# A change to a kernel

A Trainium2 kernel in raw Bass. Each change is traced through the code before it is run; then its result is given, and at the end why.

## The inputs

From the reference program:

~~~python
kernel_name = 'mk_metaformer_d1_conv_nchw256_r4_6d8907'
~~~

The reference program's inputs, by name, type and shape:

~~~text
x: float32 [32, 64, 56, 56]
L0_conv_move1_bias: float32 [64]
L0_conv_w3: float32 [64, 64, 3, 3]
L0_conv_bn1_gamma: float32 [64]
L0_conv_bn1_beta: float32 [64]
L0_conv_bn1_mean: float32 [64]
L0_conv_bn1_var: float32 [64]
L0_conv_prelu1_move: float32 [64]
L0_conv_prelu1_slope: float32 [64]
L0_conv_prelu1_bias: float32 [64]
L0_conv_move2_bias: float32 [64]
L0_conv_w_pw: float32 [64, 64, 1, 1]
L0_conv_bn2_gamma: float32 [64]
L0_conv_bn2_beta: float32 [64]
L0_conv_bn2_mean: float32 [64]
L0_conv_bn2_var: float32 [64]
L0_conv_prelu2_move: float32 [64]
L0_conv_prelu2_slope: float32 [64]
L0_conv_prelu2_bias: float32 [64]
L0_ffn_gate_w: float32 [64, 8]
L0_ffn_gate_b: float32 [8]
L0_ffn_w1: float32 [8, 64, 256]
L0_ffn_b1: float32 [8, 256]
L0_ffn_w2: float32 [8, 256, 64]
L0_ffn_b2: float32 [8, 64]
~~~

## The kernel

This version passes the check below. Parts that the changes do not touch are left out, as marked.

~~~python
import concourse.bass as bass
from concourse import mybir
from contextlib import ExitStack
def metaformer_kernel(nc, x, move1, w3, g1, be1, mu1, va1, pm1, ps1, pb1, move2, w_pw,
                      g2, be2, mu2, va2, pm2, ps2, pb2, gate_w, gate_b, w1, b1, w2, b2, out):
    fp32, bf16 = mybir.dt.float32, mybir.dt.bfloat16
    i32, u32 = mybir.dt.int32, mybir.dt.uint32
    ALU, ACT, AX = mybir.AluOpType, mybir.ActivationFunctionType, mybir.AxisListType
    ds = bass.ds
    IMAGES, C, H, W = x.shape
    E, _, F = w1.shape
    HW = H * W
    PAIRS = IMAGES // 2
    P = 2 * C
# ... lines 15 to 17 left out
    NCH = H // CHUNK_ROWS
    CW = CHUNK_ROWS * W
    TILES = -(-HW // P)
    LAST = HW - (TILES - 1) * P
    SLOTS = 2 * TILES
    assert 2 * LAST == P
    GROUP = 4
    RGROUP = 3
    NG = -(-TILES // RGROUP)
    ME = 2 * E
    GW = P + 2 * E
    HP, WP = H + 2, W + 2
    TAPS = 9
    XBUF, ZBUF = 4, 3
    GATE, TOKEN, KIND = C, C + 1, C + 2
    UNIT = C + 3
    PLACE = 4
    WIDE = 3 * C
    SUPER = 256
    SUB = SUPER // P
    TP = TOKENS // 2
    GROUPS = E * (E + 1) // 2
# ... lines 40 to 44 left out
    PACK = 1 << (HW + SUPER).bit_length()
    MID = 128
    assert NSUP - MID <= 256 and PACK * NSUP < 1 << 24
    HC = F // C
# ... lines 49 to 52 left out
    STRIDE = 12
    LOAD_AT, STORE_AFTER, ADD_AT, LAG = 63, 19, 62, 13
# ... lines 55 to 60 left out
    PIECES = (13, 12)
    assert sum(PIECES) == TILES and PIECES[0] * GROUPS + GROUPS <= 512
    FILL_ROW, OPEN_ROW = 32, 64
    KROWS = OPEN_ROW + 1
    piece_at = [sum(PIECES[:q]) for q in range(len(PIECES))]
    NPIECE = len(PIECES)
# ... lines 67 to 83 left out
    PJ = 28
    PP = HW // PJ
# ... lines 86 to 88 left out
    with ctx:
        def sb(name, shape, dt=fp32):
            return ctx.enter_context(nc.sbuf_tensor(name, shape, dt))
        def sem(name):
            return ctx.enter_context(nc.semaphore(name))
# ... lines 94 to 103 left out
        X = sb("X", [P, XBUF * HW])
# ... lines 105 to 120 left out
        var2, r0, ra, rb, rst = (sb(n, [P, SLOTS]) for n in ("var2", "r0", "ra", "rb", "rst"))
        mx, imin, ssum, prob, posn = (
            sb(n, [P, SLOTS]) for n in ("mx", "imin", "ssum", "prob", "posn"))
        rowid, newid, part, own, smaller, larger, swapped, group = (
            sb(n, [P, TILES]) for n in ("rowid", "newid", "part", "own", "smaller", "larger", "swapped", "group"))
        rowi, parti, owni = (sb(n, [P, TILES], i32) for n in ("rowi", "parti", "owni"))
        onegroup = sb("onegroup", [P, TILES, GROUPS], bf16)
        rowsel2 = sb("rowsel2", [P, PIECES[0], GROUPS])
        onenew = sb("onenew", [P, TILES, GROUPS], bf16)
        tile_tot2 = sb("tile_tot2", [KROWS, GROUPS], bf16)
        fill, opened, grown, upto, jump, every = (
            sb(n, [P, GROUPS]) for n in ("fill", "opened", "grown", "upto", "jump", "every"))
        addi = sb("addi", [P, GROUPS], i32)
        newb = sb("newb", [P, GROUPS], bf16)
        used = sb("used", [P, 1])
# ... lines 136 to 139 left out
        rowsel = sb("rowsel", [P, SLOTS, E])
        onehot = sb("onehot", [P, SLOTS, E], bf16)
        tile_tot = sb("tile_tot", [SLOTS, E], bf16)
        idx = sb("idx", [P, 2, TILES], u32)
        base = sb("base", [P, E])
        tokf = sb("tokf", [P, TILES])
# ... lines 146 to 151 left out
        ones = sb("ones", [P, P], bf16)
        earlier = sb("earlier", [SLOTS, SLOTS], bf16)
# ... lines 154 to 156 left out
        at_tile = sb("at_tile", [P, 2 * TILES - 1], bf16)
        gw2 = sb("gw2", [P, E])
        gb = sb("gb", [P, E])
        WB = sb("WB", [P, TAPS + 1, P], bf16)
        W3 = part_of(X2, P, C * TAPS)
        ABSW = part_of(X2, P, C * TAPS)
        SW = part_of(X2, P, TAPS + 1, P)
# ... lines 164 to 167 left out
        NPAR = len(PARAMS)
        PROWS = NPAR + E * HC + E
# ... lines 170 to 174 left out
        RTH = RT.rearrange("p r j (h w) -> p r j h w", h=2)
        XT = part_of(X, P, 2, SUPER)
        HB = part_of(X, P, 2, HC, SUPER)
        WR = part_of(X, P, RING, WCOLS)
        YS = part_of(X, P, 2, SUPER)
# ... lines 180 to 187 left out
        RX = ROWS[:].rearrange("p a k r -> p (a k r)")
        kinds = part_of(N2S, 1, NSUP)
        bank = [ctx.enter_context(nc.psum_tensor(f"bank{n}", [P, 512], fp32)) for n in range(8)]
        CEN, VARP, CONV, PW, SPREAD, PRE = bank[0], bank[1], bank[2:4], bank[4], bank[5], bank[7]
        second = [g > 0 and group_slot[g] == group_slot[g - 1] for g in range(NG)]
        ROWP = [PRE if second[g] else bank[6] for g in range(NG)]
        TOT0, SUM0 = SLOTS * E, SLOTS * E + E
        TOT2, SUM2 = SUM0 + E, PIECES[0] * GROUPS
# ... lines 196 to 236 left out
        s_rs = sem("row_std")
        s_sh = sem("logits_shifted")
        s_ex = sem("exponentials")
        s_oh = sem("onehot_ready")
# ... lines 241 to 247 stand in the diff
        s_t2 = sem("group_tile_totals")
        s_t2c = sem("group_totals_copied")
        s_pq = sem("group_prefix_ready")
        s_pv = sem("group_prefix_read")
        s_x2s = [sem(f"block_stored_{j}") for j in range(NCH)]
        s_rr = sem("rows_routed")
        s_sl = sem("rows_scaled")
# ... lines 255 to 277 left out
        s_past = sem("waits_passed")
        s_out = [sem("out_even_stored"), sem("out_odd_stored")]
        block = ctx.enter_context(nc.Block())
# ... lines 281 to 287 stand in the diff
            if isinstance(count, int) and count <= 0:
                return
            eng.wait_ge(s, count)
# ... lines 291 to 302 left out
        class Pair:
            def __init__(self, n, odd):
                self.n, self.odd = n, odd
            def x(self, c=0, width=HW):
                return ds((self.n % XBUF) * HW + c, width)
            def z(self, c=0, width=CW):
                return ds((self.n % ZBUF) * HW + c, width)
        def software_pipeline(eng, stage, constants=None):
            def run(i, odd):
# ... lines 312 to 318 stand in the diff
            for i in range(-1, 4):
                run(i, i % 2)
            with eng.Fori(0, PAIRS // 2 - 3) as n:
                run(n * 2 + 4, 0)
                run(n * 2 + 5, 1)
            for i in range(PAIRS - 2, PAIRS + 1):
                run(i, i % 2)
        def hidden(q):
            return (bank[2][:, 0:SUPER], bank[3][:, 0:SUPER], bank[2][:, SUPER:2 * SUPER], bank[4][:, 0:SUPER])[q]
        def image_bank(odd, g):
            return bank[1] if (odd + g) % 2 == 0 else bank[6]
        def units(p):
            return ROWS[:, p.odd].rearrange("p k (u w) -> p k u w", w=UNIT)
# ... lines 332 to 342 left out
        def _(pool):
# ... lines 344 to 349 left out
            for t, v in ((ident, 0.0), (pick_var, 0.0), (pick_bc, 0.0), (upper, 1.0), (ones, 1.0),
                         (earlier, 1.0), (PAD, 0.0), (row_weights, 0.0), (at_tile, 0.0), (earlier2, 0.0)):
# ... lines 352 to 356 left out
            step(pool.affine_select(out=ident[:], in_=ident[:], compare_op=ALU.not_equal, fill=1.0,
                                    base=0, pattern=[[-1, P]], channel_multiplier=1))
            step(pool.affine_select(out=center[:], in_=center[:], compare_op=ALU.not_equal, fill=1.0 - 1.0 / C,
                                    base=0, pattern=[[-1, P]], channel_multiplier=1))
            step(pool.affine_select(out=upper[:], in_=upper[:], compare_op=ALU.is_ge, fill=0.0,
                                    base=0, pattern=[[1, P]], channel_multiplier=-1))
            step(pool.affine_select(out=earlier[:], in_=earlier[:], compare_op=ALU.is_gt, fill=0.0,
                                    base=0, pattern=[[1, SLOTS]], channel_multiplier=-1))
            for h in range(2):
                part = pick_var[h * C:h * C + C]
# ... lines 367 to 383 left out
            step(pool.affine_select(out=earlier2[0:TILES, :], in_=earlier2[0:TILES, :], compare_op=ALU.is_gt, fill=0.0,
                                    base=0, pattern=[[1, TILES]], channel_multiplier=-1))
            step(pool.iota(SPARES[:].rearrange("p r j -> p (r j)"), pattern=[[PLACE * P, RING * SUB]], base=0,
                           channel_multiplier=PLACE, allow_small_or_imprecise_dtypes=True))
# ... lines 388 to 390 left out
            for h in range(2):
                b = slice(h * C, h * C + C)
                first, last = biases[b, :, :, h], par[b, NPAR + E * HC:PROWS]
                for e in range(E):
                    g, m, k = slice(group_at[e], group_at[e + 1]), E - e, 3 * (h * E + e)
                    pool.tensor_copy(BB[b, g, 0:KT], first[:, e:e + 1, :].to_broadcast([C, m, KT])).then_inc(s_bb, 1)
# ... lines 397 to 399 left out
                    pool.tensor_copy(BB[b, g, 2 * KT], last[:, e:E] if h else last[:, e:e + 1].to_broadcast([C, m])).then_inc(s_bb, 1)
                    pool.wait_ge(s_bb, k + 3)
            def add_block(p, j):
                wait_apart(pool, s_q2, p.n * NCH + j + 1)
                wait_apart(pool, s_x2s[j], p.n * 16)
                old = next(g for g in range(NG) if last_chunk[g] >= j and (g + 1) * RGROUP * P >= (j + 1) * CW
                           or g == NG - 1)
                wait(pool, s_tr, (p.n - 1) * NG + old + 1)
                pool.tensor_tensor(X2[:, j * CW:(j + 1) * CW], Z[:, p.z(j * CW)], X[:, p.x(j * CW, CW)],
                                   ALU.add).then_inc(s_x2, 1)
            def scatter_tiles(p, first, end):
                for k in range(first, end):
                    m = P if k < TILES - 1 else LAST
                    pool.indirect_dma_start(
                        rows, bass.IndirectOffsetOnAxis(ap=idx[0:m, p.odd, k:k + 1], axis=0),
                        ROWS[0:m, p.odd, k, :], None).then_inc(s_sc[p.odd][k // RGROUP], 16)
            def one_pass(con, rou, sca):
                for c in range(NCH):
# ... lines 418 to 429 stand in the diff
            for i in range(4):
                run(i, i % 2)
            with pool.Fori(0, PAIRS // 2 - 2) as n_i:
                run(n_i * 2 + 4, 0)
                run(n_i * 2 + 5, 1)
            for i in range(PAIRS, PAIRS + 2):
# ... lines 436 to 445 left out
        def _(sp):
            def load(p):
                sp.dma_start(X[:, p.x()], x_v[ds(p.n, 1)].rearrange("a p m -> (a p) m")).then_inc(s_x[p.odd], 16)
            load(Pair(0, 0))
# ... lines 450 to 457 left out
            sp.dma_start(gb[:, :], gate_b.rearrange("(a e) -> a e", a=1).to_broadcast([P, E])).then_inc(s_gate, 16)
            def load_block(q, odd):
                if isinstance(q, int) and q == 0:
                    for j in range(NCH):
                        sp.wait_ge(s_x2s[j], 16 * PAIRS)
                sp.dma_start(RX[:, odd * HW:odd * HW + HW], x2d[ds(q, 1)].rearrange("a p m -> (a p) m")).then_inc(s_rx[odd], 16)
# ... lines 464 to 477 left out
            def group_weights(e):
                g, m = slice(group_at[e], group_at[e + 1]), E - e
                sp.dma_start(wtab[g, 0:C, 0:F], w1[e:e + 1].to_broadcast([m, C, F])).then_inc(s_wtab, 16)
                sp.dma_start(wtab[g, C:P, 0:F], w1[e:E]).then_inc(s_wtab, 16)
                for t in range(KT):
                    rest = w2[e:E, t * P:(t + 1) * P, :]
                    for h, part in ((0, rest[0:1].to_broadcast([m, P, C])), (1, rest)):
                        at = W2_AT + (h * KT + t) * C
                        sp.dma_start(wtab[g, :, at:at + C], part).then_inc(s_wtab, 16)
# ... lines 487 to 501 left out
            for k in range(2):
                for g in range(NG):
                    sp.wait_ge(s_sc[k][g], 16 * scatters[g] * (PAIRS // 2))
            first_rows = row_pairs[0:NSUP * SUPER, :].rearrange("(b r) c -> r c b", r=SUPER)
            sp.dma_start(kinds[:, :], first_rows[0, KIND:KIND + 1, :], allow_slow_non_contiguous=True).then_inc(s_kind, 16)
            def load_rows(k, u):
                sp.dma_start(RT[:, u], row_pairs[ds(k * SUPER, SUPER), :].rearrange("(p j) c -> p j c", j=SUB)).then_inc(s_rt[u], 16)
# ... lines 509 to 515 left out
            def results_back(q, odd):
                last = LOAD_AT - LAG + odd * STRIDE
                for u in range(RING):
                    wait_apart(sp, s_back[u], (q - odd) * (SIDE * 16 * SUB // RING // 2) + ((last - u) // RING + 1) * (16 * SUB))
# ... lines 520 to 534 left out
            def store3(q, odd):
                wait(sp, s_c3, NG3 * (q + 1))
                sp.dma_start(out_v[ds(q, 1)].rearrange("a p m -> (a p) m"),
                             RX[:, odd * HW:odd * HW + HW]).then_inc(s_out[odd], 16)
# ... lines 539 to 564 left out
            for k in range(2):
                sp.wait_ge(s_out[k], 16 * PAIRS // 2)
        @block.tensor
        def _(pe):
            mm = nc.tensor.matmul
            pe.wait_ge(s_fill, FILLS)
            def parameters():
                pe.wait_ge(s_setstep, 1)
                nc.tensor.transpose(PRE[0:P, 0:PROWS], prow[:, :], ident[0:PROWS, 0:PROWS]).then_inc(s_setp, 1)
            def sign_weights():
                pe.wait_ge(s_gate, 48)
                mm(PW[:, GATE_AT:GATE_AT + E], center[:, :], gw2[:, :], start=True, stop=True)
                pe.wait_ge(s_sgn, 4)
                for t0 in range(0, TAPS + 1, GROUP):
                    bk = (CONV[0], CONV[1], PW)[t0 // GROUP]
                    for t in range(t0, min(t0 + GROUP, TAPS + 1)):
                        last = nc.tensor.transpose(bk[:, (t - t0) * P:(t - t0 + 1) * P], SW[:, t, :], ident[:, :])
                    last.then_inc(s_setp, 1)
            def bias_row():
                pe.wait_ge(s_gw, 1)
                mm(PRE[0:KROWS, 0:GW], col(CB).to_broadcast([P, KROWS]), row_weights[:, :],
                   start=True, stop=True).then_inc(s_setp, 1)
            def center_chunk(cen, c, alone):
                wait(pe, s_sq, cen.n * NCH + c - alone)
                mm(centered(c, alone)[:, 0:CW], center[:, :], X[:, cen.x(c * CW, CW)],
# ... lines 590 to 596 left out
            def group_piece(p, q):
                n, k0 = PIECES[q], piece_at[q]
                pe.wait_ge(s_t2c, p.n + 1)
                wait(pe, s_pv, p.n * NPIECE + q)
                if q == 0:
                    mm(PRE[:, SUM2:SUM2 + GROUPS], ones[0:TILES, :], tile_tot2[0:TILES, :], start=True, stop=True)
                mm(PRE[:, 0:n * GROUPS], upper[:, :], onegroup[:, k0:k0 + n, :].rearrange("p k g -> p (k g)"),
                   start=True, stop=False)
                for k in range(n):
                    last = mm(PRE[:, k * GROUPS:(k + 1) * GROUPS],
# ... lines 607 to 613 stand in the diff
                    norm, jn = (nor, c - 1) if c else (con, NCH - 1)
                    for_rows, rows_slot = (con, c) if c >= 2 else (rou, c + NCH)
                    if cen and c == 0:
                        wait(pe, s_x[cen.odd], (cen.n - cen.odd) * 8 + 16)
                        center_chunk(cen, 0, alone)
                    if con:
                        wait(pe, s_s1, con.n * NCH + min(c + 2, NCH))
                        wait(pe, s_z1, con.n * NCH + c - 1)
                        for t in range(TAPS):
                            dy, dx = t // 3, t % 3
                            last = mm(CONV[(con.odd + c) % 2][:, 0:CW], WB[:, t, :],
# ... lines 625 to 643 stand in the diff
                        wait(pe, s_xn, norm.n * NCH + jn)
                        mm(SPREAD[:, 0:CW], pick_bc[:, jn, :], RSTD1[:, :], start=True, stop=True).then_inc(s_bc, 1)
                    if late:
                        pe.wait_ge(s_s2, late.n * NCH + j + 1)
                        wait(pe, s_z2, late.n * NCH + j)
                        mm(PW[:, 0:CW], WB[:, TAPS, :], S2[:, (late.odd + j) % 2, :], start=True, stop=True).then_inc(s_pw, 1)
                    if for_rows:
                        for g in range(NG):
                            if group_slot[g] != rows_slot:
                                continue
# ... lines 654 to 660 stand in the diff
                                pe.wait_ge(s_br, 1)
                            m = len(group_tiles[g])
                            mm(ROWP[g][:, 0:m * GW], ones[0:KROWS, :], biasrow[:, 0:m, :].rearrange("p k w -> p (k w)"),
                               start=True, stop=False)
                            for k in group_tiles[g]:
                                at = k % RGROUP * GW
                                last = mm(ROWP[g][:, at:at + GW], X2[:, k * P:(k + 1) * P],
# ... lines 668 to 675 stand in the diff
                           start=True, stop=False)
                        by_expert = PRE[:, 0:SLOTS * E].rearrange("p (s e) -> p e s", e=E)
                        for e in range(E):
                            last = mm(by_expert[:, e, :], tile_tot[:, e:e + 1].to_broadcast([SLOTS, P]), earlier[:, :],
                                      start=False, stop=e == E - 1)
                        last.then_inc(s_pf, 1)
                    if cen:
                        if c < NCH - 1:
                            center_chunk(cen, c + 1, alone)
                        pe.wait_ge(s_sq, cen.n * NCH + c + 1)
                        if c == 0:
# ... lines 687 to 693 stand in the diff
            def super_pass(k, ring, t=True, l1=True, l2=True, back=True):
                if t:
                    u = (ring + 1) % RING
                    wait(pe, s_rt[u], (k + 1 - u) * (32 // RING) + 32)
                    wait_apart(pe, s_xt, k + 1)
                    for d in range(SUB):
                        for h in range(2):
                            last = mm(PT[h * C:h * C + C, d * P:(d + 1) * P], RTH[:, u, d, h, 0:C], ident[:, :],
                                      start=True, stop=True)
                    last.then_inc(s_pt, 1)
                if l1:
# ... lines 705 to 707 left out
                    for q in range(HC):
                        b = slice(q % 2 * C, q % 2 * C + C)
                        mm(hidden(q), WR[b, ring, q // 2 * P:(q // 2 + 1) * P], XT[b, ring % 2, :],
                           start=True, stop=True).then_inc(s_h, 1)
                if l2:
# ... lines 713 to 716 left out
                    for q in range(HC):
                        h = q % 2
                        at = W2_AT + (h * KT + q // 2) * C
                        last = mm(YT[h * C:h * C + C, 0:SUPER], WR[:, b, at:at + C], HB[:, b % 2, q, :],
                                  start=q < 2, stop=q >= HC - 2)
                    last.then_inc(s_y, 1)
                if back:
# ... lines 724 to 726 left out
                    for d in range(SUB):
                        last = nc.tensor.transpose(YB[:, d * P:(d + 1) * P], YS[:, b, d * P:(d + 1) * P], ident[:, :])
                    last.then_inc(s_yb, 1)
# ... lines 730 to 732 left out
            def image_group(q, odd, g):
# ... lines 734 to 736 left out
                for j in range(GROUP):
                    t = (g * GROUP + j) * P
                    last = nc.tensor.transpose(image_bank(odd, g)[:, j * PP:(j + 1) * PP], T3(odd)[:, t:t + P], ident[0:PP, 0:PP])
                last.then_inc(s_t3, 1)
# ... lines 741 to 756 left out
            for q in range(2 * ROUNDS, PAIRS):
# ... lines 758 to 760 left out
        def _(act):
            A = nc.scalar.activation
# ... lines 763 to 767 left out
            A(ABSP[:, :], WPW[:, :], ACT.Abs).then_inc(s_absw, 1)
            act.wait_ge(s_zero, 1)
            for h in range(2):
# ... lines 771 to 777 stand in the diff
                    for_rows, rows_slot = (con, c) if c >= 2 else (rou, c + NCH)
                    if nor and c == 0:
                        act.wait_ge(s_v1, nor.n + 1)
                        A(RA1[:, :], VAR1[:, :], ACT.Abs_reciprocal_sqrt).then_inc(s_sd1, 1)
                    if cen:
                        act.wait_ge(s_cen, cen.n * NCH + c + 1)
                        wait_apart(act, s_x2, (cen.n - ZBUF) * NCH + c + 1)
                        src = centered(c, not (nor or con))[:, 0:CW]
                        A(Z[:, cen.z(c * CW)], src, ACT.Copy).then_inc(s_xc, 1)
                        wait(act, s_vp, cen.n * NCH + c - 1)
                        A(SQ[:, (cen.odd + c) % 2, :], src, ACT.Square).then_inc(s_sq, 1)
                        if not (nor or con) and c == 2:
                            act.wait_ge(s_setstep, VAR_STEP)
                            A(col(TS, 2), col(TA, 2), ACT.Abs_reciprocal_sqrt).then_inc(s_setsd, 1)
                    if nor and c == 0:
                        wait_apart(act, s_sd1, nor.n + 1)
                        A(RB1[:, :], RA1[:, :], ACT.Square).then_inc(s_nw, 1)
                    if con:
                        wait_apart(act, s_z1, con.n * NCH + c + 1)
                        A(N1[:, c % 2, :], Z[:, con.z(c * CW)], ACT.Relu, bias=col(NB1P), scale=-1.0).then_inc(s_n1, 1)
# ... lines 798 to 806 left out
                    if con:
                        wait_apart(act, s_q1, con.n * NCH + c + 1)
                        A(S2[:, (con.odd + c) % 2, :], Z[:, con.z(c * CW)], ACT.Sign, bias=col(SG2)).then_inc(s_s2, 1)
                    if rou and c == 2:
                        act.wait_ge(s_rv, rou.n + 1)
                        A(r0[:, :], var2[:, :], ACT.Abs_reciprocal_sqrt).then_inc(s_rs, 1)
# ... lines 813 to 820 stand in the diff
                        for g in range(NG):
                            if group_slot[g] != rows_slot:
                                continue
# ... lines 824 to 831 left out
                            A(units(for_rows)[:, g * RGROUP:g * RGROUP + n, 0:2, 0:C],
# ... lines 833 to 835 left out
            software_pipeline(act, one_pass, s_const)
            PT, YT = bank[0], bank[5]
            def super_pass(k, ring, t=True, h=True, y=True, wide=True):
                if t:
# ... lines 840 to 842 left out
                    A(XT[:, b, :], PT[:, 0:SUPER], ACT.Copy).then_inc(s_xt, 1)
                if h:
                    wait(act, s_y, k - 1)
                    for q in (1, 0, 2):
                        wait(act, s_h, HC * k + (2 if q == 1 else HC - 1))
                        at = B1_AT + q % 2 * KT + q // 2
                        last = A(HB[:, ring % 2, q, :], hidden(q), ACT.Relu, bias=WR[:, ring, at:at + 1])
                    last.then_inc(s_ha, 1)
# ... lines 851 to 870 left out
        def _(dve):
# ... lines 872 to 930 left out
            rest, low = part16(rowsel), part16(cand)
            dve.wait_ge(s_setp, 5)
            step(V.memset(biasrow[:], 0.0))
            step(V.tensor_copy(high, PRE[0:KROWS, 0:GW]))
            step(V.tensor_tensor(rest, PRE[0:KROWS, 0:GW], high, ALU.subtract))
            step(V.tensor_copy(middle, rest))
            step(V.tensor_tensor(low, rest, middle, ALU.subtract))
            for r, piece in ((0, high), (FILL_ROW, middle), (OPEN_ROW, low)):
                step(V.tensor_copy(biasrow[r:r + 1], piece[r:r + 1].unsqueeze(1).to_broadcast([1, RGROUP, GW])))
            dve.sem_inc(s_br, 1)
            over = lambda ap, m: ap.unsqueeze(1).to_broadcast([P, SLOTS, m])
            spread = lambda ap: ap.unsqueeze(2).to_broadcast([P, SLOTS, E])
            images = lambda ap: ap.rearrange("p (h k) -> p k h", h=2)
            def route(p, c):
                r = [ROUTE_AT[c]]
                def op(ins, s=None):
                    if s is not None:
                        ins.then_inc(s, 1)
                        return
                    r[0] += 1
                    ins.then_inc(s_route, 1)
                    wait(dve, s_route, p.n * NROUTE + r[0])
# ... lines 953 to 955 left out
                if c == 1:
# ... lines 957 to 959 left out
                    op(V.scalar_tensor_tensor(out=rst[:], in0=rb[:], scalar=1.5, in1=r0[:], op0=ALU.add, op1=ALU.mult))
                    V.tensor_tensor(logit[:], LOGS[:, p.odd], spread(rst[:]), ALU.mult).then_inc(s_lr, 1)
                    dve.wait_ge(s_lr, p.n + 1)
# ... lines 963 to 1063 stand in the diff
                    for_rows, rows_slot = (con, c) if c >= 2 else (rou, c + NCH)
                    first = nor and c == 0
                    if first:
                        wait(dve, s_vp, (nor.n + 1) * NCH)
                        V.tensor_scalar(VAR1[:, :], VARP[0:2 * NCH, 0:CW], EPS_C, None, ALU.add).then_inc(s_v1, 1)
                    if con:
                        dve.wait_ge(s_cv, con.n * NCH + c + 1)
                        z = Z[:, con.z(c * CW)]
                        V.scalar_tensor_tensor(out=z, in0=CONV[(con.odd + c) % 2][:, 0:CW], scalar=col(S_), in1=z,
                                               op0=ALU.mult, op1=ALU.add).then_inc(s_z1, 1)
                    if norm:
                        dve.wait_ge(s_bc, norm.n * NCH + jn + 1)
# ... lines 1076 to 1085 stand in the diff
                    if late:
                        dve.wait_ge(s_pw, late.n * NCH + j + 1)
                        z = Z[:, late.z(j * CW)]
                        V.scalar_tensor_tensor(out=z, in0=PW[:, 0:CW], scalar=col(S_ + 1), in1=z,
                                               op0=ALU.mult, op1=ALU.add).then_inc(s_z2, 1)
                    if con:
                        dve.wait_ge(s_n1, con.n * NCH + c + 1)
                        z = Z[:, con.z(c * CW)]
                        V.scalar_tensor_tensor(out=z, in0=N1[:, c % 2, :], scalar=col(OM1), in1=z,
                                               op0=ALU.mult, op1=ALU.add).then_inc(s_q1, 1)
                    if first:
                        wait(dve, s_nw, nor.n * 2 + 2)
# ... lines 1098 to 1105 stand in the diff
                        V.scalar_tensor_tensor(out=z, in0=N2[:, j % 2, :], scalar=col(OMS), in1=z,
                                               op0=ALU.mult, op1=ALU.add).then_inc(s_q2, 1)
                    if for_rows:
# ... lines 1109 to 1119 stand in the diff
                    wait(dve, s_h, HC * k + HC)
                    wait(dve, s_y, k - 1)
                    q = HC - 1
                    at = B1_AT + q % 2 * KT + q // 2
                    V.tensor_scalar(HB[:, ring % 2, q, :], hidden(q), WR[:, ring, at:at + 1],
                                    0.0, ALU.add, ALU.max).then_inc(s_hb, 1)
                if fin:
# ... lines 1127 to 1135 left out
                    gstep(V.tensor_tensor(Y2[:].rearrange("p j (h c) -> p j h c", h=2),
                                          YB[:, 0:SUB * P].rearrange("p (j h c) -> p j h c", j=SUB, h=2),
                                          RTH[:, u, :, :, GATE:GATE + 1].to_broadcast([P, SUB, 2, C]), ALU.mult))
                    V.tensor_tensor(PAIRNO[:, u, :], RT[:, u, :, TOKEN], SPARES[:, u, :], ALU.max)
                    V.tensor_scalar(FINITE[:], Y2[:], 0.0, 0.0, ALU.mult, ALU.is_equal)
                    gstep(V.tensor_scalar(SGN[:], Y2[:], 0.0, None, ALU.is_gt))
                    gstep(V.scalar_tensor_tensor(out=SGN[:], in0=Y2[:], scalar=0.0, in1=SGN[:], op0=ALU.is_lt, op1=ALU.subtract))
# ... lines 1143 to 1145 left out
            def add_group(q, odd, g):
# ... lines 1147 to 1149 left out
                part = RX[:, odd * HW:odd * HW + HW].rearrange("p (t j) -> p j t", j=PJ)[:, g * GROUP:(g + 1) * GROUP, :]
                V.scalar_tensor_tensor(out=part, in0=image_bank(odd, g)[:, 0:GROUP * PP].rearrange("p (j t) -> p j t", t=PP),
                                       scalar=col(CB), in1=part, op0=ALU.add, op1=ALU.add).then_inc(s_c3, 1)
# ... lines 1153 to 1188 left out
~~~

## The check

Each version is built for the chip and then run in the instruction-level simulator with its race detector on. The run must end, and the outputs must be finite and agree with the reference within bounds. A version can fail by a data race, a semaphore race, a deadlock, NaN or inf, wrong values, a read of memory that it has not written, or a refusal by the build. The simulator fills memory that was never written with NaN and refuses most reads of bytes that still belong to an earlier tile.

## Change 1, to the kernel above

~~~diff
--- before.py
+++ after.py
@@ -241,7 +241,6 @@
         s_tt = sem("tile_totals")
         s_of = sem("tile_offsets")
         s_pf = sem("prefix_ready")
-        s_pb = sem("prefix_read")
         s_og = sem("group_onehot_ready")
         s_ng = sem("new_blocks_ready")
         s_nb = sem("new_blocks_selected")
@@ -281,7 +280,8 @@
         FILLS = 26
         GATE_AT = 3 * P
         VAR_STEP = 3
-        ROUTE_AT = (0, 0, 5, 14, 14, 17, 17, 23, 31)
+        ROUTE_AT = (0, 0, 5, 7, 8, 11, 12, 14, 14, 14, 15, 17, 17, 18, 24, 24, 27, 31)
+        SLICES = 5
         NROUTE = ROUTE_AT[-1]
         GSTEPS = 4
         def wait(eng, s, count):
@@ -312,7 +312,7 @@
                 pick = lambda k: Pair(i + k, (odd + k) % 2)
                 static = isinstance(i, int)
                 ok = lambda k: not static or 0 <= i + k < PAIRS
-                stage(*(pick(k) if ok(k) else None for k in (2, 1, 0, -1)))
+                stage(*(pick(k) if ok(k) else None for k in (2, 1, 0, -1, -2)))
             run(-2, 0)
             if constants:
                 eng.wait_ge(constants, 1)
@@ -418,12 +418,12 @@
                     late, j = (con, c - 1) if c else (rou, NCH - 1)
                     if late:
                         add_block(late, j)
-                    if sca:
-                        if c == 0:
+                    if sca and c:
+                        if c == 1:
                             wait_apart(pool, s_rr, sca.n + 1)
                             wait_apart(pool, s_rw, sca.n + 1)
                             wait_apart(pool, s_pad, sca.n * 16 + 16)
-                        scatter_tiles(sca, c * TILES // NCH, (c + 1) * TILES // NCH)
+                        scatter_tiles(sca, (c - 1) * TILES // (NCH - 1), c * TILES // (NCH - 1))
             def run(i, odd):
                 pick = lambda k: Pair(i + k, (odd + k) % 2) if not isinstance(i, int) or 0 <= i + k < PAIRS else None
                 one_pass(pick(0), pick(-1), pick(-2))
@@ -607,7 +607,7 @@
                               earlier2[:, k0 + k:k0 + k + 1].to_broadcast([KROWS, P]), tile_tot2[:, :],
                               start=False, stop=k == n - 1)
                 last.then_inc(s_pq, 1)
-            def one_pass(cen, nor, con, rou):
+            def one_pass(cen, nor, con, rou, old):
                 alone = not (nor or con)
                 for c in range(NCH):
                     late, j = (con, c - 1) if c else (rou, NCH - 1)
@@ -625,19 +625,8 @@
                                       S1[:, con.odd, c * CHUNK_ROWS + dy:(c + 1) * CHUNK_ROWS + dy, dx:dx + W],
                                       start=t == 0, stop=t == TAPS - 1)
                         last.then_inc(s_cv, 1)
-                    if rou and c == 4:
-                        pe.wait_ge(s_oh, rou.n + 1)
-                        for e in range(E):
-                            last = mm(PRE[0:SLOTS, TOT0 + e:TOT0 + e + 1], onehot[:, :, e], ones[:, 0:1],
-                                      start=True, stop=True)
-                        last.then_inc(s_tt, 1)
-                    if rou and c == 5:
-                        pe.wait_ge(s_og, rou.n + 1)
-                        pe.wait_ge(s_pb, rou.n + 1)
-                        for k in range(TILES):
-                            last = mm(PRE[0:TILES, TOT2:TOT2 + GROUPS], at_tile[:, TILES - 1 - k:2 * TILES - 1 - k],
-                                      onegroup[:, k, :], start=k == 0, stop=k == TILES - 1)
-                        last.then_inc(s_t2, 1)
+                    if rou and c == 6:
+                        group_piece(rou, 0)
                     if norm:
                         if c == 1:
                             pe.wait_ge(s_r1, norm.n + 1)
@@ -654,7 +643,7 @@
                             wait(pe, s_x2, for_rows.n * NCH + last_chunk[g] + 1)
                             before = [b for b in range(g) if second[b] == second[g]]
                             if second[g] and not before:
-                                wait(pe, s_rr, for_rows.n)
+                                wait(pe, s_pv, for_rows.n * NPIECE)
                             else:
                                 wait(pe, s_st, for_rows.n * NG + (before[-1] + 1 if before else 0))
                             if g == 0 and isinstance(for_rows.n, int) and for_rows.n == 0:
@@ -668,8 +657,11 @@
                                           row_weights[:, :], start=False, stop=k == group_tiles[g][-1])
                             last.then_inc(s_tr, 1)
                     if rou and c == 5:
-                        group_piece(rou, 0)
-                    if rou and c == 4:
+                        pe.wait_ge(s_og, rou.n + 1)
+                        for k in range(TILES):
+                            last = mm(PRE[0:TILES, TOT2:TOT2 + GROUPS], at_tile[:, TILES - 1 - k:2 * TILES - 1 - k],
+                                      onegroup[:, k, :], start=k == 0, stop=k == TILES - 1)
+                        last.then_inc(s_t2, 1)
                         pe.wait_ge(s_of, rou.n + 1)
                         mm(PRE[:, SUM0:SUM0 + E], ones[0:SLOTS, :], tile_tot[:, :], start=True, stop=True)
                         mm(PRE[:, 0:SLOTS * E], upper[:, :], onehot[:].rearrange("p s e -> p (s e)"),
@@ -687,7 +679,13 @@
                             wait(pe, s_v1, cen.n)
                         mm(VARP[0:2 * NCH, 0:CW], pick_var[:, c, :], SQ[:, (cen.odd + c) % 2, :],
                            start=c == 0, stop=c == NCH - 1).then_inc(s_vp, 1)
-                    if rou and c == 5:
+                    if rou and c == 4:
+                        pe.wait_ge(s_oh, rou.n + 1)
+                        for e in range(E):
+                            last = mm(PRE[0:SLOTS, TOT0 + e:TOT0 + e + 1], onehot[:, :, e], ones[:, 0:1],
+                                      start=True, stop=True)
+                        last.then_inc(s_tt, 1)
+                    if rou and c == 6:
                         group_piece(rou, 1)
             software_pipeline(pe, one_pass, s_const)
             PT, YT, YB = bank[0], bank[5], bank[7]
@@ -771,7 +769,7 @@
                 b = slice(h * C, h * C + C)
                 A(SW[b, 0:TAPS, b], W3[b, :].rearrange("o (i t) -> o t i", t=TAPS), ACT.Sign).then_inc(s_sgn, 1)
                 A(SW[b, TAPS, b], WPW[b, :], ACT.Sign).then_inc(s_sgn, 1)
-            def one_pass(cen, nor, con, rou):
+            def one_pass(cen, nor, con, rou, old):
                 for c in range(NCH):
                     late, j = (con, c - 1) if c else (rou, NCH - 1)
                     norm, jn = (nor, c - 1) if c else (con, NCH - 1)
@@ -813,8 +811,8 @@
                     if rou and c == 3:
                         act.wait_ge(s_sh, rou.n + 1)
                         A(expo[:], shifted[:], ACT.Exp).then_inc(s_ex, 1)
-                    if rou and c == 4:
-                        act.wait_ge(s_sl, rou.n + 1)
+                    if rou and c == 6:
+                        wait(act, s_sl, (rou.n + 1) * SLICES)
                         A(units(rou)[:, :, 2, 0:C], units(rou)[:, :, 0, 0:C], ACT.Copy).then_inc(s_rw, 1)
                     if for_rows:
                         r, odd = for_rows.n, for_rows.odd
@@ -963,101 +961,118 @@
                     op(V.tensor_tensor(logit[:], logit[:], over(gb[:, :], E), ALU.add))
                     op(V.tensor_reduce(mx[:], logit[:], AX.X, ALU.max))
                     op(V.tensor_tensor(shifted[:], logit[:], spread(mx[:]), ALU.subtract), s_sh)
-                    both = units(p)[:, :, 0:2, 0:C]
-                    V.tensor_tensor(both, both, images(rst[:]).unsqueeze(3).to_broadcast([P, TILES, 2, C]), ALU.mult).then_inc(s_sl, 1)
                 if c == 2:
                     dve.wait_ge(s_sh, p.n + 1)
                     op(V.scalar_tensor_tensor(out=cand[:], in0=shifted[:], scalar=0.0, in1=over(iota8[:, :], E),
                                               op0=ALU.is_ge, op1=ALU.mult))
                     op(V.tensor_reduce(imin[:], cand[:], AX.X, ALU.min))
+                if c == 3:
                     op(V.tensor_tensor(onehot[:], over(iota8[:, :], E), spread(imin[:]), ALU.is_equal))
                     V.memset(onehot[LAST:P, TILES - 1, :], 0.0)
                     op(V.memset(onehot[LAST:P, SLOTS - 1, :], 0.0), s_oh)
+                if c == 4:
                     V.tensor_tensor(smaller[:], imin[:, 0:TILES], imin[:, TILES:SLOTS], ALU.min)
                     V.tensor_tensor(swapped[:], imin[:, 0:TILES], imin[:, TILES:SLOTS], ALU.is_gt)
                     op(V.tensor_tensor(larger[:], imin[:, 0:TILES], imin[:, TILES:SLOTS], ALU.max))
                     op(V.scalar_tensor_tensor(out=group[:], in0=smaller[:], scalar=1.0, in1=smaller[:], op0=ALU.add, op1=ALU.mult))
                     op(V.scalar_tensor_tensor(out=group[:], in0=group[:], scalar=-0.5, in1=larger[:], op0=ALU.mult, op1=ALU.add))
+                if c == 5:
                     op(V.tensor_tensor(onegroup[:], iota_group[:, :].unsqueeze(1).to_broadcast([P, TILES, GROUPS]),
                                        group[:, :].unsqueeze(2).to_broadcast([P, TILES, GROUPS]), ALU.is_equal))
                     op(V.memset(onegroup[LAST:P, TILES - 1, :], 0.0), s_og)
+                if c == 6:
                     dve.wait_ge(s_ex, p.n + 1)
                     op(V.tensor_reduce(ssum[:], expo[:], AX.X, ALU.add))
                     op(V.reciprocal(prob[:], ssum[:]))
-                if c == 3:
+                if c == 7:
                     dve.wait_ge(s_tt, p.n + 1)
                     op(V.tensor_copy(tile_tot[:, :], PRE[0:SLOTS, TOT0:TOT0 + E]), s_of)
-                if c == 4:
-                    dve.wait_ge(s_pf, p.n + 1)
-                    op(V.tensor_tensor(rowsel[:], PRE[:, 0:SLOTS * E].rearrange("p (s e) -> p s e", e=E),
-                                       over(base[:, :], E), ALU.add))
-                    op(V.tensor_tensor(base[:, :], base[:, :], PRE[:, SUM0:SUM0 + E], ALU.add), s_pb)
-                    op(V.tensor_tensor(rowsel[:], rowsel[:], onehot[:], ALU.mult))
-                    op(V.tensor_reduce(posn[:], rowsel[:], AX.X, ALU.add))
+                if c == 8:
                     three = lambda ap: ap.unsqueeze(2).to_broadcast([P, TILES, 3])
                     V.tensor_scalar(units(p)[:, :, :, KIND].bitcast(i32), three(group[:, :]), float(GROUPS), None, ALU.add)
                     V.tensor_tensor(units(p)[:, :, :, TOKEN], three(tokf[:, :]), three(swapped[:, :]), ALU.subtract)
+                if c == 9:
+                    dve.wait_ge(s_pf, p.n + 1)
+                    dve.wait_ge(s_t2, p.n + 1)
+                    op(V.tensor_tensor(rowsel[:], PRE[:, 0:SLOTS * E].rearrange("p (s e) -> p s e", e=E),
+                                       over(base[:, :], E), ALU.add))
+                    V.tensor_tensor(base[:, :], base[:, :], PRE[:, SUM0:SUM0 + E], ALU.add)
+                    V.tensor_copy(tile_tot2[FILL_ROW:FILL_ROW + 1, :], fill[FILL_ROW:FILL_ROW + 1, :])
+                    V.tensor_scalar(tile_tot2[OPEN_ROW:KROWS, :], opened[OPEN_ROW:KROWS, :], -float(MID), None, ALU.add)
+                    op(V.tensor_copy(tile_tot2[0:TILES, :], PRE[0:TILES, TOT2:TOT2 + GROUPS]), s_t2c)
+                if c == 10:
+                    op(V.tensor_tensor(rowsel[:], rowsel[:], onehot[:], ALU.mult))
+                    op(V.tensor_reduce(posn[:], rowsel[:], AX.X, ALU.add))
+                def piece(q):
+                    n, k = PIECES[q], slice(piece_at[q], piece_at[q] + PIECES[q])
+                    dve.wait_ge(s_pq, p.n * NPIECE + q + 1)
+                    op(V.tensor_tensor(rowsel2[:, 0:n, :], PRE[:, 0:n * GROUPS].rearrange("p (k g) -> p k g", g=GROUPS),
+                                       onegroup[:, k, :], ALU.mult), s_pv)
+                def piece_rows(q):
+                    n, k = PIECES[q], slice(piece_at[q], piece_at[q] + PIECES[q])
+                    dve.wait_ge(s_pv, p.n * NPIECE + q + 1)
+                    op(V.tensor_reduce(rowid[:, k], rowsel2[:, 0:n, :], AX.X, ALU.add))
+                if c == 11:
+                    dve.wait_ge(s_pq, p.n * NPIECE + 1)
+                    V.tensor_tensor(grown[:], fill[:], PRE[:, SUM2:SUM2 + GROUPS], ALU.add)
+                    piece(0)
+                if c == 12:
+                    piece_rows(0)
+                if c == 13:
+                    piece(1)
+                    piece_rows(1)
+                    op(V.tensor_scalar(addi[:], grown[:], -1.0, None, ALU.add))
+                    op(V.tensor_scalar(addi[:], addi[:], SUPER.bit_length() - 1, None, ALU.arith_shift_right))
+                    op(V.tensor_tensor_scan(upto[:], every[:], addi[:], used[:, 0:1], ALU.mult, ALU.add))
+                    op(V.scalar_tensor_tensor(out=newb[:], in0=upto[:], scalar=-float(MID), in1=addi[:],
+                                              op0=ALU.add, op1=ALU.subtract), s_ng)
+                    V.scalar_tensor_tensor(out=fill[:], in0=addi[:], scalar=-float(SUPER), in1=grown[:],
+                                           op0=ALU.mult, op1=ALU.add)
+                    V.tensor_copy(used[:], upto[:, GROUPS - 1:GROUPS])
+                    V.tensor_scalar(tokf[:], tokf[:], float(PLACE * HW), None, ALU.add)
+                    op(V.scalar_tensor_tensor(out=jump[:], in0=upto[:], scalar=-1.0, in1=opened[:],
+                                              op0=ALU.add, op1=ALU.subtract))
+                    op(V.scalar_tensor_tensor(out=jump[:], in0=addi[:], scalar=0.0, in1=jump[:],
+                                              op0=ALU.is_gt, op1=ALU.mult))
+                    V.tensor_tensor(opened[:], opened[:], jump[:], ALU.add)
+                if c == 14:
+                    dve.wait_ge(s_ng, p.n + 1)
+                    op(V.tensor_tensor(onenew[:], onegroup[:], newb[:, :].unsqueeze(1).to_broadcast([P, TILES, GROUPS]),
+                                       ALU.mult), s_nb)
                     V.scalar_tensor_tensor(out=units(p)[:, :, 0:2, GATE], in0=images(posn[:]), scalar=float(CAPACITY),
                                            in1=images(prob[:]), op0=ALU.is_lt, op1=ALU.mult)
                     V.scalar_tensor_tensor(out=units(p)[:, :, 2, GATE], in0=posn[:, 0:TILES], scalar=float(CAPACITY),
                                            in1=prob[:, 0:TILES], op0=ALU.is_lt, op1=ALU.mult)
-                if c == 5:
-                    dve.wait_ge(s_t2, p.n + 1)
-                    V.tensor_copy(tile_tot2[FILL_ROW:FILL_ROW + 1, :], fill[FILL_ROW:FILL_ROW + 1, :])
-                    V.tensor_scalar(tile_tot2[OPEN_ROW:KROWS, :], opened[OPEN_ROW:KROWS, :], -float(MID), None, ALU.add)
-                    op(V.tensor_copy(tile_tot2[0:TILES, :], PRE[0:TILES, TOT2:TOT2 + GROUPS]), s_t2c)
-                if c >= 6:
-                    q = c - 6
-                    n, k = PIECES[q], slice(piece_at[q], piece_at[q] + PIECES[q])
-                    dve.wait_ge(s_pq, p.n * NPIECE + q + 1)
-                    if q == 0:
-                        V.tensor_tensor(grown[:], fill[:], PRE[:, SUM2:SUM2 + GROUPS], ALU.add)
-                    op(V.tensor_tensor(rowsel2[:, 0:n, :], PRE[:, 0:n * GROUPS].rearrange("p (k g) -> p k g", g=GROUPS),
-                                       onegroup[:, k, :], ALU.mult), s_pv)
-                    dve.wait_ge(s_pv, p.n * NPIECE + q + 1)
-                    op(V.tensor_reduce(rowid[:, k], rowsel2[:, 0:n, :], AX.X, ALU.add))
-                    if q == 0:
-                        op(V.tensor_scalar(addi[:], grown[:], -1.0, None, ALU.add))
-                        op(V.tensor_scalar(addi[:], addi[:], SUPER.bit_length() - 1, None, ALU.arith_shift_right))
-                        op(V.tensor_tensor_scan(upto[:], every[:], addi[:], used[:, 0:1], ALU.mult, ALU.add))
-                        op(V.scalar_tensor_tensor(out=newb[:], in0=upto[:], scalar=-float(MID), in1=addi[:],
-                                                  op0=ALU.add, op1=ALU.subtract), s_ng)
-                        V.scalar_tensor_tensor(out=fill[:], in0=addi[:], scalar=-float(SUPER), in1=grown[:],
-                                               op0=ALU.mult, op1=ALU.add)
-                        V.tensor_copy(used[:], upto[:, GROUPS - 1:GROUPS])
-                        V.tensor_scalar(tokf[:], tokf[:], float(PLACE * HW), None, ALU.add)
-                        op(V.scalar_tensor_tensor(out=jump[:], in0=upto[:], scalar=-1.0, in1=opened[:],
-                                                  op0=ALU.add, op1=ALU.subtract))
-                        op(V.scalar_tensor_tensor(out=jump[:], in0=addi[:], scalar=0.0, in1=jump[:],
-                                                  op0=ALU.is_gt, op1=ALU.mult))
-                        V.tensor_tensor(opened[:], opened[:], jump[:], ALU.add)
-                    if q == 1:
-                        dve.wait_ge(s_ng, p.n + 1)
-                        op(V.tensor_tensor(onenew[:], onegroup[:], newb[:, :].unsqueeze(1).to_broadcast([P, TILES, GROUPS]),
-                                           ALU.mult), s_nb)
-                    if q == NPIECE - 1:
-                        op(V.tensor_scalar(rowi[:], rowid[:], float(PACK * MID), None, ALU.add))
-                        V.tensor_scalar(owni[:], rowi[:], PACK.bit_length() - 1, None, ALU.arith_shift_right)
-                        op(V.tensor_scalar(parti[:], rowi[:], PACK - 1, None, ALU.bitwise_and))
-                        dve.wait_ge(s_nb, p.n + 1)
-                        op(V.tensor_reduce(newid[:], onenew[:], AX.X, ALU.add))
-                        op(V.scalar_tensor_tensor(out=newid[:], in0=newid[:], scalar=float(MID - 1), in1=owni[:],
-                                                  op0=ALU.add, op1=ALU.subtract))
-                        op(V.scalar_tensor_tensor(out=newid[:], in0=parti[:], scalar=float(SUPER + 1), in1=newid[:],
-                                                  op0=ALU.is_ge, op1=ALU.mult))
-                        op(V.tensor_tensor(own[:], owni[:], newid[:], ALU.add))
-                        op(V.scalar_tensor_tensor(out=part[:], in0=own[:], scalar=float(SUPER), in1=parti[:],
-                                                  op0=ALU.mult, op1=ALU.add))
-                        V.scalar_tensor_tensor(out=idx[:, p.odd, :], in0=part[:], scalar=float(PLACE), in1=swapped[:],
-                                               op0=ALU.mult, op1=ALU.subtract).then_inc(s_rr, 1)
+                if c == 15:
+                    op(V.tensor_scalar(rowi[:], rowid[:], float(PACK * MID), None, ALU.add))
+                    V.tensor_scalar(owni[:], rowi[:], PACK.bit_length() - 1, None, ALU.arith_shift_right)
+                    op(V.tensor_scalar(parti[:], rowi[:], PACK - 1, None, ALU.bitwise_and))
+                    dve.wait_ge(s_nb, p.n + 1)
+                    op(V.tensor_reduce(newid[:], onenew[:], AX.X, ALU.add))
+                if c == 16:
+                    op(V.scalar_tensor_tensor(out=newid[:], in0=newid[:], scalar=float(MID - 1), in1=owni[:],
+                                              op0=ALU.add, op1=ALU.subtract))
+                    op(V.scalar_tensor_tensor(out=newid[:], in0=parti[:], scalar=float(SUPER + 1), in1=newid[:],
+                                              op0=ALU.is_ge, op1=ALU.mult))
+                    op(V.tensor_tensor(own[:], owni[:], newid[:], ALU.add))
+                    op(V.scalar_tensor_tensor(out=part[:], in0=own[:], scalar=float(SUPER), in1=parti[:],
+                                              op0=ALU.mult, op1=ALU.add))
+                    V.scalar_tensor_tensor(out=idx[:, p.odd, :], in0=part[:], scalar=float(PLACE), in1=swapped[:],
+                                           op0=ALU.mult, op1=ALU.subtract).then_inc(s_rr, 1)
                 assert r[0] == ROUTE_AT[c + 1]
+            def scale_rows(p, i):
+                k = slice(i * TILES // SLICES, (i + 1) * TILES // SLICES)
+                n = k.stop - k.start
+                both = units(p)[:, k, 0:2, 0:C]
+                V.tensor_tensor(both, both, images(rst[:])[:, k].unsqueeze(3).to_broadcast([P, n, 2, C]),
+                                ALU.mult).then_inc(s_sl, 1)
             def row_squares(p, g):
                 dve.wait_ge(s_st, p.n * NG + g + 1)
                 n = len(group_tiles[g])
                 V.tensor_reduce(SSQ[:, p.odd, :].rearrange("p (h k) -> p k h", h=2)[:, g * RGROUP:g * RGROUP + n, :],
                                 SQR[:, (p.odd * NG + g) % 2, 0:n, :].rearrange("p k (h c) -> p k h c", h=2),
                                 AX.X, ALU.add).then_inc(s_ss, 1)
-            def one_pass(cen, nor, con, rou):
+            def one_pass(cen, nor, con, rou, old):
                 for c in range(NCH):
                     late, j = (con, c - 1) if c else (rou, NCH - 1)
                     norm, jn = (nor, c - 1) if c else (con, NCH - 1)
@@ -1076,10 +1091,12 @@
                         dve.wait_ge(s_xc, norm.n * NCH + jn + 1)
                         z = Z[:, norm.z(jn * CW)]
                         V.tensor_tensor(z, z, SPREAD[:, 0:CW], ALU.mult).then_inc(s_xn, 1)
-                    if rou and c == 2:
-                        route(rou, 0)
-                    if rou and c == 6:
-                        route(rou, 7)
+                    if old and c == 0:
+                        route(old, 14)
+                    if rou and c >= 2:
+                        route(rou, {2: 0, 3: 2, 4: 5, 5: 8, 6: 11}[c])
+                    if rou and c == 5:
+                        scale_rows(rou, 4)
                     if first:
                         wait(dve, s_nw, nor.n * 2 + 1)
                         V.tensor_tensor(RB1[:, :], RB1[:, :], VAR1[:, :], ALU.mult).then_inc(s_nw, 1)
@@ -1098,8 +1115,12 @@
                         wait(dve, s_bc, nor.n * NCH)
                         V.scalar_tensor_tensor(out=RSTD1[:, :], in0=RB1[:, :], scalar=-3.0, in1=RA1[:, :],
                                                op0=ALU.add, op1=ALU.mult).then_inc(s_r1, 1)
-                    if rou and c in (3, 4, 5):
-                        route(rou, {3: 2, 4: 3, 5: 5}[c])
+                    if old and c == 0:
+                        route(old, 15)
+                    if rou and c >= 3:
+                        route(rou, {3: 3, 4: 6, 5: 9, 6: 12}[c])
+                    if rou and c == 4:
+                        scale_rows(rou, 1)
                     if late:
                         dve.wait_ge(s_n2, late.n * NCH + j + 1)
                         z = Z[:, late.z(j * CW)]
@@ -1109,11 +1130,17 @@
                         for g in range(NG):
                             if group_slot[g] == rows_slot:
                                 row_squares(for_rows, g)
-                    if rou and c == 2:
-                        route(rou, 1)
-                    if rou and c in (4, 5):
-                        route(rou, {4: 4, 5: 6}[c])
+                    if old and c == 0:
+                        route(old, 16)
+                    if rou and c >= 2:
+                        route(rou, {2: 1, 3: 4, 4: 7, 5: 10, 6: 13}[c])
+                    if rou and c in (3, 4):
+                        scale_rows(rou, 0 if c == 3 else 2)
+                    if rou and c == 4:
+                        scale_rows(rou, 3)
             software_pipeline(dve, one_pass)
+            for c in (14, 15, 16):
+                route(Pair(PAIRS - 1, (PAIRS - 1) % 2), c)
             YB = bank[7]
             def super_pass(k, ring, h=True, fin=True):
                 if h:
~~~

### Trace

1. The hunks in order.
 - `s_pb` is dropped.
 - `ROUTE_AT` grows to 18 entries and `SLICES = 5` is added.
 - `stage` gets a fifth pair, `old` (i-2).
 - Pool scatters move from c = 0..6 to c = 1..6.
 - PE: `group_piece(rou, 0)` moves to c == 6 after the convolution. The wait for the `second` row group becomes `s_pv`. The `s_t2` matmuls move next to the `s_of`/`s_pf` block at c == 5. The `s_tt` matmuls go to the end of c == 4, and piece 1 to the end of c == 6. All of these use PRE, which is bank 7.
 - ACT: the unit-2 copy moves to c == 6 on `s_sl`, now 5 per pair.
 - DVE: `route` is cut into stages 0..16, `scale_rows` makes five slices, stages 14..16 run as `old` at c == 0, and a tail follows the pipeline.

2. Shapes. `PIECES = (13, 12)` gives TILES = 25. This fits HW = 3136, C = 64, P = 128, LAST = 64, W = 56, CW = 448, NCH = 7. `13*GROUPS + GROUPS <= 512` with GROUPS = E(E+1)/2 fits E = 8, GROUPS = 36. Then SLOTS = 50, TOT0 = 400, SUM0 = 408, TOT2 = 416 (to 452), SUM2 = 468 (to 504), all in bank 7.

3. Does `assert r[0] == ROUTE_AT[c + 1]` hold? Counting `op` without a semaphore: stage 1 ends at 5; stage 2 adds 2 (7); 3 adds 1 (8); 4 adds 3 (11); 5 adds 1 (12); 6 adds 2 (14); 7 and 8 add 0; 9 adds 1 (15); 10 adds 2 (17); 11 adds 0; 12 adds 1 (18); 13 adds 6 (24); 14 adds 0; 15 adds 3 (27); 16 adds 4 (31). The tuple matches.

4. Are the stages in order on `s_route`? c2 runs 0, 1; c3 runs 2, 3, 4; c4 runs 5, 6, 7; c5 runs 8, 9, 10; c6 runs 11, 12, 13. The next pass at c0 runs 14, 15, 16 for `old`, before the next pair's stage 0 at c2. At i = PAIRS, `old` is PAIRS-2, and the tail runs PAIRS-1. Each pair counts 31 once.

5. Do values carried into the next pass survive? Stages 14..16 read `onegroup`, `newb`, `posn`, `prob`, `rowid`, `swapped`. They are rewritten at c4 or later (stages 5, 13, 10, 6, 12, 4), except `swapped`, rewritten by stage 4 at c3. All are after c0 on the same engine. `onenew` is waited on through `s_nb`, `newb` through `s_ng`.

6. Slices: i*25//5 gives 0-5, 5-10, up to 20-25. The calls are index 0 at c3, 1, 2, 3 at c4, 4 at c5. ACT at c6 waits `(rou.n + 1) * SLICES`, that is 5 for pair 0. The view `images(rst[:])[:, k]` is [P, 5, 2], broadcast over C. `rst` is produced by an `op` that waits, in stage 1. Closed.

7. Scatters: (c-1)*25//6 gives 0-4, 4-8, 8-12, 12-16, 16-20, 20-25; all 25 are covered. `s_rr` for `sca` = i-2 comes from DVE at c0 of the same pass, before any DVE wait that depends on those scatters. GATE is written in stage 14, ahead of the `s_rr` increment in stage 16 on the FIFO queue. ACT's rows for `con` reuse the same parity; its exact waits are left out. By the last-chunk geometry a first group at c2 needs tiles 0-2, which Pool issues at c1, and group 1 at c3 needs tiles 3-5, issued by c2. No cycle appears.

8. Is there a cycle around the new PE order? The end of PE c4 waits `s_oh` (DVE c3). PE c5 waits `s_og` (DVE c4, first place) and `s_of` (DVE c4, third place). DVE stage 9 at c5 waits `s_pf`, given by PE c5. PE c6 piece 0 waits `s_t2c` from stage 9. DVE stage 11 waits `s_pq`. Piece 1 waits `s_pv` from stage 11, and stage 13, last in DVE c6, waits piece 1. The chain only goes forward, so no deadlock.

9. Bank 7, access by access. Row group in PRE at next c0: `wait(pe, s_pv, for_rows.n * NPIECE)` follows both piece reads and the `grown` read before them. The pieces follow `s_t2c`, which comes after the stage 9 reads. The `s_pf` matmuls follow `s_of`. These close.

10. What orders the `s_t2` matmuls? They now wait only on `pe.wait_ge(s_og, rou.n + 1)` and write `PRE[0:TILES, TOT2:TOT2 + GROUPS]`. The DVE read before them is stage 7, `V.tensor_copy(tile_tot[:, :], PRE[0:SLOTS, TOT0:TOT0 + E])`, whose end is `s_of`. In DVE order `s_og` comes from stage 5 (c4, first place) and the copy is stage 7 (c4, third place). So `s_og` precedes the copy. `pe.wait_ge(s_of, rou.n + 1)` stands after the t2 matmuls, too late for them.

11. Can another PE wait supply the order? At c5 in a middle pass: `s_z1` needs 4 chunks (DVE c3), `s_xn` needs 4 (DVE c4, before the first place), `s_z2` needs 4 (before `row_squares`), and `s_x2` for a group at c5 goes through `s_q2`, also before the third place. None follows stage 7. In the last pass (i = PAIRS) `cen`, `nor` and `con` are None, so at c5 PE goes from the tt matmuls to `s_og` and straight into 25 t2 matmuls. Meanwhile DVE does stage 6, one slice and then the copy. Nothing orders the copy with the matmuls.

12. Do the two accesses meet? Columns 400-408 and 416-452 are disjoint, so no value is spoilt by overlap. Partitions 0-24 and 0-49 share quadrant 0 of bank 7. The Trainium skill's PSUM page says a TensorE write and a VectorE read of one bank and quadrant at the same time raise a collision even at disjoint columns, and it asks for a guard by bank. The earlier version ordered t2 by `s_pb` behind reads of columns 0-416, also disjoint from TOT2; it ordered the tile-total copy too, through `s_of` and `s_pf`. That protection is gone.

13. Remaining places: `tile_tot2` is rewritten at stage 9 after the prior pair's piece 1 was read (`s_pv`), and `rowsel2` is rewritten only after `piece_rows(0)` waited. Both close.

14. Weighing: counts, slices, the carried stages and the wait order all close. The one open fault is t2 writing bank 7 while stage 7 may still read it, present for every pair and with least cover in the last pass. Whether it is reported depends on the detector judging by bank. The forecast is a data race on PSUM bank 7.

Verdict before the run: it fails with a data race (chance of passing: 33 in 100).

### Result

The version failed with a data race.

~~~text
PsumBankConflict: PSUM bank conflict (core 0): PE WRITE(bank7) and the earlier DVE READ(bank7) both use PSUM bank 7, partitions 0-31, and nothing orders them: the earlier instruction is DVE instruction #159 and engine PE is only synchronized with DVE instructions through #157.
Prior Instruction I-10232 : DVE TensorCopy wait:S[tile_totals]>=1 out=[dt.bfloat16@tile_tot_set:[[8, 50], [1, 8]]] in=[dt.float32@bank7_set+400:[[512, 50], [1, 8]]]  update:S[tile_offsets]++1
Current Instruction I-3883 :  PE Matmult wait:S[group_onehot_ready]>=1 out=[dt.float32@bank7_set+416:[[512, 25], [1, 36]]] in=[dt.bfloat16@onegroup_set:[[900, 128], [1, 36]], dt.bfloat16@at_tile_set+24:[[49, 128], [1, 25]]] start_tensor_calc=True stop_tensor_calc=False tile_size=(128, 32) tile_position=(0, 0) 
  F
~~~

## Trying a fix

Steps 10 to 12 found this. The message's DVE #159 is the copy from `bank7_set+400` that raises `tile_offsets` (`s_of`); PE knows DVE only through #157 when it writes +416. The existing `s_of` wait must precede the t2 matmuls.

~~~diff
--- before.py
+++ after.py
@@ -659,9 +659,9 @@
                     if rou and c == 5:
                         pe.wait_ge(s_og, rou.n + 1)
+                        pe.wait_ge(s_of, rou.n + 1)
                         for k in range(TILES):
                             last = mm(PRE[0:TILES, TOT2:TOT2 + GROUPS], at_tile[:, TILES - 1 - k:2 * TILES - 1 - k],
                                       onegroup[:, k, :], start=k == 0, stop=k == TILES - 1)
                         last.then_inc(s_t2, 1)
-                        pe.wait_ge(s_of, rou.n + 1)
                         mm(PRE[:, SUM0:SUM0 + E], ones[0:SLOTS, :], tile_tot[:, :], start=True, stop=True)
                         mm(PRE[:, 0:SLOTS * E], upper[:, :], onehot[:].rearrange("p s e -> p (s e)"),
~~~

The first t2 matmul now follows the stage 7 read of bank 7, and the prefix matmuls stay behind the same wait in PE order. Stage 7 needs `s_tt`, which PE raises at c4, so the earlier wait closes no cycle. No semaphore count changes. The remaining risk is a second fault that the first hid, in ACT's left-out waits, the delayed scatters or the carried stages; the printed order of those looks sound. Chance of passing: 82 in 100.

The patched version passed the check.

The run confirms that, with the `s_of` wait ahead of the t2 matmuls, the check ends with no race, deadlock or wrong value; the patched version was not run on a chip. The patch cures the fault and adds no new wait, since the same one stood a few lines lower. The new stages, slices and scatters stay, and no run tested those hunks alone.

## Why change 1 failed

The Trainium skill's PSUM page gives the rule that decides the case: two engines on one bank and quadrant need an order, whatever the address. Before the change PE had passed its own `s_of` wait at `c == 4`, ahead of these matmuls at `c == 5`, and `s_pb`, whose chain ran back through `s_pf` to `s_of`, covered the tile-total copy as well. The change dropped `s_pb` and also placed the matmuls ahead of the `s_of` wait.

On a chip the same page says that an overlap raises `PSUM_COLLISION` and may corrupt the read. Whether the two would overlap in time there is not run.

The trace in hindsight. Steps 10 to 12 decided it, and the run of the patched version bears them out. The failing run also settles the doubt in step 14 on whether the detector judges by bank.

Step 9 says "The pieces follow `s_t2c`, which comes after the stage 9 reads." The `base` read is issued before the copy with `s_t2c` and has no semaphore of its own, so this holds by queue order.

Step 2 inferred C, W and E, whose values the printed code does not give; the patterns [8, 50] and [1, 36] and the row of 900 = 25*36 in the message bear out the routing shapes. Step 7 on ACT rests on left-out waits; the passing run shows no fault there.

To carry over. When stages that share a PSUM bank are reordered or a semaphore is dropped, list every access that another engine makes to that bank and quadrant, reads and writes, disjoint columns included, and check that each is ordered before or after each matmul write, by a wait or by a chain of waits.
